# A change to a kernel

A Trainium2 kernel in raw Bass. Each change is traced through the code before it is run; then its result is given, and at the end why.

## The inputs

From the reference program:

~~~python
kernel_name = 'mk_xattn_ffn_d1_seqx_r4_e16a37'
~~~

The reference program's inputs, by name, type and shape:

~~~text
x: float32 [128, 128, 256]
ctx_1024: float32 [128, 128, 256]
L0_xattn_wq_w: float32 [256, 256]
L0_xattn_wq_b: float32 [256]
L0_xattn_wk_w: float32 [256, 256]
L0_xattn_wk_b: float32 [256]
L0_xattn_wv_w: float32 [256, 256]
L0_xattn_wv_b: float32 [256]
L0_xattn_wo_w: float32 [256, 256]
L0_xattn_wo_b: float32 [256]
L0_ffn_Wg: float32 [8, 256]
L0_ffn_ln_scale: float32 [8, 256]
L0_ffn_ln_bias: float32 [8, 256]
L0_ffn_W1: float32 [8, 256, 64]
L0_ffn_b1: float32 [8, 64]
L0_ffn_W2: float32 [8, 64, 256]
L0_ffn_b2: float32 [8, 256]
~~~

## The kernel

This version passes the check below. Parts that the changes do not touch are left out, as marked.

~~~python
from contextlib import ExitStack
import concourse.bass as bass
from concourse import mybir
F32 = mybir.dt.float32
F32R = mybir.dt.float32r
BF16 = mybir.dt.bfloat16
ALU = mybir.AluOpType
ACT = mybir.ActivationFunctionType
AX_X = mybir.AxisListType.X
P = 128
EPS = 1e-5
FAR = -float(2**30)
def at(per_group, group, k):
    return group * per_group + k
def wait(engine, semaphore, value):
    if value > 0:
        engine.wait_ge(semaphore, value)
def xattn_moe(nc, x, ctx_in, wq, bq, wk, bk, wv, bv, wo, bo, wg, ln_s, ln_b, w1, b1, w2, b2, out):
    BATCH, T, D = x.shape
    E, _, HID = w1.shape
    DH = 16
    H = D // DH
    C = D // P
    HC = H // C
    GB = 4
    GT = GB * T
    GROUPS = BATCH // GB
    UNITS = GB * C
    MC = E * HID // P
    LAST = GROUPS - 1
    EC = P // HID
# ... lines 32 to 34 left out
    NPROD = len(Q_PARTS)
    KP = NPROD * DH
    PACK = 16 * NPROD
    EP = 32
    HP = 2 * DH
    ITEMS = 10
# ... lines 41 to 43 left out
    x2_dram = nc.dram_tensor("x2_scratch", [BATCH, T, D], F32, kind="Internal").ap()
    x2_v = x2_dram.rearrange("(g b) t d -> g t b d", b=GB)
    with ExitStack() as stack:
        def sb(name, shape, dt=F32):
            return stack.enter_context(nc.sbuf_tensor(name, shape, dt))
        def sem(name):
            return stack.enter_context(nc.semaphore(name))
# ... lines 51 to 59 stand in the diff
        cols = sb("cols", [P, 3 * C + MC])
        erows = sb("erows", [3 * E, D])
        ecols = sb("ecols", [P, C, 3 * E])
        wg_pad = sb("wg_pad", [P, C, EP])
        c1 = sb("c1", [P, MC])
        bo_row = sb("bo_row", [1, D])
        bo_all = sb("bo_all", [P, D])
        b2f = sb("b2f", [3 * EP, D])
        b2r = sb("b2r", [3 * EP, D])
        b2p = sb("b2p", [3 * EP, D], BF16)
        rank = sb("rank", [P, E])
# ... lines 71 to 77 left out
        neg_half = sb("neg_half", [P, GB])
        neg_one = sb("neg_one", [P, GB])
        neg_mean = sb("neg_mean", [P, GB])
        shift = sb("shift", [P, GB])
        eps = sb("eps", [P, GB])
        xn = sb("xn", [P, GB, D])
        xT = [sb("xT" + part, [P, C, GT]) for part in ("_hi", "_lo")]
        cT = [sb("cT" + part, [P, C, GT]) for part in ("_hi", "_lo")]
        z32 = [sb("q32", [P, C, GT]), sb("k32", [P, C, GT])]
        parts = [sb("q_parts", [P, 3, C, GT], BF16), sb("k_parts", [P, 3, C, GT], BF16)]
        packed = [[sb(f"{z}_packed{n}", [P, H, GT], BF16) for n in range(2)] for z in "qk"]
        v1 = [sb(f"v{n}", [P, GB, H, HP]) for n in range(2)]
        xb = [sb(f"xb{n}", [P, GB, D]) for n in range(2)]
        negmax = [sb(f"negmax{n}", [P, HC]) for n in range(2)]
# ... lines 92 to 99 stand in the diff
        aT = [[sb(f"aT{n}{part}", [P, C, P]) for part in ("_hi", "_lo")] for n in range(2)]
        SPLIT = ((0, 0), (0, 1), (1, 0))
        def rows_of(packed_n):
            return packed_n[:, :, :].rearrange("p h t -> p (h t)").bitcast(F32).rearrange("p (m t) -> p m t", t=GT)
        hT_hi, hT_lo = ([rows_of(packed[0][n])[:, k * MC:(k + 1) * MC, :] for n in range(2)] for k in range(2))
        xhT_hi, xhT_lo = ([rows_of(packed[1][n])[:, k * C:(k + 1) * C, :] for n in range(2)] for k in range(2))
        xhT = z32
        hidden32 = [pT[m // 2][:, m % 2 * GT:(m % 2 + 1) * GT] for m in range(MC)]
        logitT = sb("logitT", [P, P])
        top = sb("top", [P, GB])
        hit = sb("hit", [P, GB, E])
        first = sb("first", [P, GB, E])
        onehot = sb("onehot", [P, GB, 3, EP], BF16)
# ... lines 113 to 116 left out
        s_ps = psum("s_ps", [P, 2 * 512])
        st_ps = psum("st_ps", [P, 2 * 512])
        pv_ps = psum("pv_ps", [P, 512])
        t_ps = psum("t_ps", [P, 512])
        pp_ps = [psum(f"pp_ps{n}", [P, 512]) for n in range(2)]
        pv = pv_ps[:].rearrange("p (h d) -> p h d", h=H)
        attnT_ps = t_ps[:, 0:D]
        maxT_ps = t_ps[0:2 * HC, D:D + P // 2].bitcast(BF16)
        def slot(m, j):
            return j * C + m
        Y_BANK = (0, 1, 0, 0)
        def y_ps(b):
            return pp_ps[Y_BANK[b]][:, 0:D]
# ... lines 130 to 139 stand in the diff
        pk = [[sem(f"{z}_packed_done{n}") for n in range(2)] for z in "qk"]
        s_bn, s_mv, s_ve, s_nm, s_rstd, s_shift, s_xn, s_xb = (sem(n) for n in (
            "bn_stats_done", "mean_var_done", "var_eps_done", "neg_mean_done", "rstd_done", "shift_done", "xn_done",
            "xb_done"))
        ld_mx = [sem(f"max_rows_loaded{n}") for n in range(2)]
        s_tl = sem("transposed_lo_done")
        s_pp, s_pe = sem("projection_in_psum"), sem("projection_kept")
        s_r, s_mid, s_lo = sem("remainder_done"), sem("mid_done"), sem("lo_done")
        s_s, s_red, s_hi, s_mp, s_mt, s_mte, s_st, s_exp, s_pv, s_rc, s_nrm = (sem(n) for n in (
            "scores_ready", "max_done", "max_hi_done", "max_parts_done", "max_transposed", "max_kept",
            "scoresT_ready", "exp_done", "pv_ready", "recip_done", "attn_normed"))
# ... lines 151 to 173 stand in the diff
            "bn_stats", "mean_var", "var_eps", "rstd1", "var2a", "var2", "var2_eps", "rstd2", "rstd12", "xhat"))
        (f_tr, f_tre, f_g, f_gk, f_oh, f_ot, f_ote, f_h, f_he, f_y, f_out) = (sem("ffn_" + n) for n in (
            "xhatT_in_psum", "xhatT_kept", "logits_ready", "routing_step", "onehot_done", "onehotT_in_psum",
            "onehotT_kept", "hidden_in_psum", "hidden_kept", "out_in_psum", "out_done"))
        f_hh, f_hl, f_xh, f_xl, f_cp = (sem("ffn_" + n) for n in (
            "hidden_hi_done", "hidden_lo_done", "xhatT_hi_done", "xhatT_lo_done", "x2_copied"))
        f_gl, f_gle = sem("ffn_logitsT_in_psum"), sem("ffn_logitsT_kept")
        GK = 5
        tr_ps = pp_ps
        h_ps = [s_ps[:, 0:512], s_ps[:, 512:1024]]
        o_ps = [st_ps[:, 0:D], st_ps[:, 512:512 + D]]
# ... lines 185 to 187 left out
        def ffn_load(sp, n):
            src = x2_v[n]
            wait(sp, f_xn, at(GB, n - 2, GB))
            wait(sp, f_cp, at(1, n - 2, 1))
            sp.dma_start(xin[n % 2][:], src).then_inc(f_ld[n % 2], 16)
        def ffn_sync(sp):
            def store(n):
                dst = out_v[n]
# ... lines 196 to 238 left out
        def ffn_act(act):
# ... lines 240 to 250 left out
            def copy(n):
                act.wait_ge(f_ld[n % 2], (n // 2 + 1) * 16)
                wait(act, f_st[n % 2], (n // 2) * 16)
                a.copy(xb[n % 2][:], xin[n % 2][:]).then_inc(f_cp, 1)
# ... lines 255 to 258 left out
            def group(n):
                keep_onehot(n)
                for m in range(MC):
# ... lines 262 to 264 left out
                    if m == 1 and n < LAST:
                        if n == 0:
                            act.wait_ge(st_x2[1], 8 * GROUPS)
                        copy(n + 1)
# ... lines 269 to 273 left out
        def ffn_stats_of(dve, n):
            v = nc.vector
            dve.wait_ge(f_ld[n % 2], (n // 2 + 1) * 16)
            for b in range(GB):
# ... lines 278 to 284 stand in the diff
            v = nc.vector
            dve.wait_ge(f_r12, at(1, n, 1))
            wait(dve, f_tr, at(C, n - 1, C))
            for b in range(GB):
                v.tensor_scalar(xn[:, b, :], xin[n % 2][:, b, :], mv[:, b, 0:1], rstd[:, b:b + 1],
                                ALU.subtract, ALU.mult).then_inc(f_xn, 1)
        def ffn_dve(dve):
# ... lines 292 to 312 left out
            def add(n, b):
# ... lines 314 to 354 left out
        def ffn_pe(pe):
            t = nc.tensor
            def turn(n, c):
                wait(pe, f_tre, at(C, n - 1, c + 1))
                for b in range(GB):
                    if c == 0:
                        pe.wait_ge(f_xn, at(GB, n, b + 1))
                    mm = t.transpose(tr_ps[c][:, b * T:(b + 1) * T], xn[:, b, c * P:(c + 1) * P], ident[:])
                mm.then_inc(f_tr, 1)
            def gate(n):
                pe.wait_ge(f_tre, at(C, n, C))
                wait(pe, f_gk, at(GK, n, 0))
                for c in range(C):
                    for b in range(GB):
                        mm = t.matmul(gT_ps[b * EP:(b + 1) * EP, :], wg_pad[:, c, :], xhT[n % 2][:, c, b * T:(b + 1) * T],
# ... lines 370 to 374 left out
            def turn_onehot(n):
                pe.wait_ge(f_gk, at(GK, n, GK))
                wait(pe, f_ote, at(1, n, 0))
                for b in range(GB):
                    mm = t.transpose(onehotT_ps[:, b * T:(b + 1) * T], onehot[:, b, :, :], ident_bf[:])
# ... lines 380 to 391 left out
            def mask(n, m):
                if m == 0:
                    pe.wait_ge(f_ote, at(1, n, 1))
                t.matmul(h_ps[m % 2], far_sel[:, EC * m:EC * (m + 1), :], offhotT[n % 2][0:E, :],
                         start=False, stop=True).then_inc(f_h, 1)
            def output(n, b):
                o = o_ps[b % 2]
                tok = slice(b * T, (b + 1) * T)
                wait(pe, f_out, at(GB, n, b - 1))
                for m in range(MC):
                    if b == 0:
                        pe.wait_ge(f_hl, at(MC, n, m + 1))
                    for k, (h, w) in enumerate(((hT_hi, w2_hi), (hT_hi, w2_lo), (hT_lo, w2_hi))):
# ... lines 405 to 410 stand in the diff
            gate(0)
            turn_logits(0)
            def group(n):
# ... lines 414 to 419 left out
                for m in range(2, MC):
# ... lines 421 to 425 left out
                for b in range(GB):
                    output(n, b)
                    if b == 1 and more:
                        gate(n + 1)
                    if b == 2 and more:
# ... lines 431 to 438 stand in the diff
            def load_x(g):
                src = x_v[g]
                wait(sp, s_xb, at(1, g - 2, 1))
                sp.dma_start(xin[g % 2][:], src).then_inc(ld_x[g % 2], 16)
            def load_c(g):
                wait(sp, s_pp, at(ITEMS, g - 1, 4))
                sp.dma_start(cin[:], c_v[g]).then_inc(ld_c, 16)
            def store_x2(g):
                dst = x2_v[g]
                wait(sp, s_x2, at(GB, g, GB))
                sp.dma_start(dst, xb[g % 2][:]).then_inc(st_x2[g % 2], 16)
            def pack(g, z, part):
                if part == 0:
                    sp.wait_ge(s_pe, at(ITEMS, g, 6 + 2 * z))
                elif part == 1:
                    sp.wait_ge(s_mid, at(2, g, z + 1))
                else:
                    sp.wait_ge(s_lo, at(2, g, z + 1))
                for i, which in enumerate((Q_PARTS, K_PARTS)[z]):
                    if which == part:
                        sp.dma_start(packed[z][g % 2][i:KP:NPROD, :, :].rearrange("d (h c) t -> d h (c t)", c=C),
                                     parts[z][:, part, :, :].rearrange("p c t -> p (c t)")).then_inc(pk[z][g % 2], 16)
            def load_max(n, u):
# ... lines 462 to 486 stand in the diff
                    pack(0, z, part)
# ... lines 488 to 494 stand in the diff
                    load_max(*later(g, 0, 2))
                if g < LAST:
                    pack(g + 1, 0, 0)
# ... lines 498 to 526 left out
            for n in range(2):
                sp.wait_ge(s_xb, GROUPS - 1 + n)
                sp.wait_ge(st_x2[n], 16)
                ffn_load(sp, n)
            store_x2(LAST)
            for n in range(2):
                sp.wait_ge(st_x2[n], 8 * GROUPS)
            ffn_sync(sp)
        @block.gpsimd
# ... lines 536 to 557 stand in the diff
                wait(pool, s_xn, at(GB, n - 1, GB))
                pool.wait_ge(s_ve, at(1, n, 1))
                g.tensor_tensor(rstd[:], ve[:], neg_half[:], ALU.pow).then_inc(s_rstd, 1)
                g.tensor_tensor(neg_mean[:], mv[:, :, 0], neg_one[:], ALU.mult).then_inc(s_nm, 1)
                pool.wait_ge(s_rstd, at(1, n, 1))
                pool.wait_ge(s_nm, at(1, n, 1))
                g.tensor_tensor(shift[:], neg_mean[:], rstd[:], ALU.mult).then_inc(s_shift, 1)
            def lo(n, z):
                pool.wait_ge(s_mid, at(2, n, z + 1))
                g.tensor_tensor(parts[z][:, 2, :, :], z32[z][:], parts[z][:, 1, :, :], ALU.subtract).then_inc(s_lo, 1)
            def residual(n):
                pool.wait_ge(s_xn, at(GB, n, GB))
                wait(pool, st_x2[n % 2], (n // 2) * 16)
                for b in range(GB):
# ... lines 572 to 582 stand in the diff
                if n + 2 <= LAST:
                    norm(n + 2)
                if n < LAST:
                    lo(n + 1, 1)
                    residual(n + 1)
# ... lines 588 to 591 left out
        def _(act):
            a = nc.scalar
            def keep_max(n, u):
                act.wait_ge(s_mt, at(UNITS, n, u + 1))
                wait(act, ld_mx[u % 2], 16 * at(UNITS // 2, n, u // 2))
                a.copy(negmaxT[u % 2][:], maxT_ps).then_inc(s_mte, 1)
# ... lines 598 to 601 left out
            def item(n, k):
                act.wait_ge(s_pp, at(ITEMS, n, k + 1))
                ps = pp_ps[k % 2]
                if k < 4:
                    last = a.copy((xT, cT)[k // 2][0][:, k % 2, :].bitcast(F32R), ps[:])
                elif k < 8:
                    z, m = (k - 4) // 2, k % 2
                    if m == 0:
                        wait(act, pk[z][(n - 1) % 2], ((n - 1) // 2 + 1) * PACK)
                    bias = cols[:, z * C + m:z * C + m + 1]
                    last = a.activation(parts[z][:, 0, m, :], ps[:], ACT.Identity, bias=bias)
                else:
                    b = 2 * (k - 8)
                    last = a.copy(v1[n % 2][:, b:b + 2, :, 0:DH],
                                  ps[:].rearrange("p (b h d) -> p b h d", b=2, d=DH))
                last.then_inc(s_pe, 1)
            def normalise(n):
                act.wait_ge(s_shift, at(1, n, 1))
                wait(act, s_pp, at(ITEMS, n - 1, 2))
                for b in range(GB):
                    a.activation(xn[:, b, :], xin[n % 2][:, b, :], ACT.Identity, bias=shift[:, b:b + 1],
                                 scale=rstd[:, b:b + 1]).then_inc(s_xn, 1)
            def keep_attn(n, b):
                act.wait_ge(s_at, at(GB, n, b + 1))
                wait(act, s_y, at(GB, n, b - 1))
                a.copy(aT[b % 2][0][:].bitcast(F32R), attnT_ps.rearrange("p (c t) -> p c t", c=C)).then_inc(s_ath, 1)
            def mid(n, z):
                act.wait_ge(s_r, at(4, n, 2 * z + 2))
                a.copy(parts[z][:, 1, :, :], z32[z][:]).then_inc(s_mid, 1)
            def exp(n, u):
# ... lines 632 to 659 stand in the diff
                more, more2 = n < LAST, n + 2 <= LAST
                for u in range(UNITS):
# ... lines 662 to 668 left out
                    if more and u == 1:
                        mid(n + 1, 0)
# ... lines 671 to 688 left out
                    if more2 and u == 5:
                        item(n + 2, 1)
                    if more2 and u == 6:
                        item(n + 2, 3)
                    if more2 and u == 7:
                        item(n + 2, 4)
# ... lines 695 to 698 left out
            keep_attn(LAST, GB - 1)
            ffn_act(act)
# ... lines 701 to 711 stand in the diff
                wait(dve, s_mv, at(GB, n - 1, b + 1))
                v.bn_stats(stats[:, b, :], xin[n % 2][:, b, :]).then_inc(s_bn, 1)
            def mean_of(n, b):
                dve.wait_ge(s_bn, at(GB, n, b + 1))
                if b == 0:
                    wait(dve, s_shift, at(1, n - 1, 1))
                v.bn_aggr(mv[:, b, :], stats[:, b, :]).then_inc(s_mv, 1)
            def remainder(n, k):
                z, m = (k - 4) // 2, k % 2
                dve.wait_ge(s_pe, at(ITEMS, n, k + 1))
                if m == 0:
                    wait(dve, s_lo, at(2, n - 1, z + 1))
                v.scalar_tensor_tensor(z32[z][:, m, :], pp_ps[m][:], cols[:, z * C + m:z * C + m + 1],
                                       parts[z][:, 0, m, :], ALU.add, ALU.subtract).then_inc(s_r, 1)
# ... lines 726 to 735 left out
            def norm(n, b):
# ... lines 737 to 739 left out
                wait(dve, s_at, at(GB, n, b))
                v.tensor_tensor(attn[:], pv[:, :, 0:DH], recip[:].unsqueeze(2).broadcast_to([P, H, DH]),
                                ALU.mult).then_inc(s_nrm, 1)
            def rest_of_attn(n, b):
                dve.wait_ge(s_ath, at(GB, n, b + 1))
                hi, lo = aT[b % 2]
                v.tensor_tensor(lo[:].bitcast(F32R), attnT_ps.rearrange("p (c t) -> p c t", c=C), hi[:],
                                ALU.subtract).then_inc(s_ate, 1)
            def lower(n, k):
                hi, lo = (xT, cT)[k // 2]
                dve.wait_ge(s_pe, at(ITEMS, n, k + 1))
                v.tensor_tensor(lo[:, k % 2, :].bitcast(F32R), pp_ps[k % 2][:], hi[:, k % 2, :],
                                ALU.subtract).then_inc(s_tl, 1)
            def residual(n, b):
                dve.wait_ge(s_y, at(GB, n, b + 1))
                if b == 0:
# ... lines 756 to 813 stand in the diff
            mean_of(2, 0)
            def group(n):
                more, more2 = n < LAST, n + 2 <= LAST
                for u in range(UNITS):
                    done = turned_at(n, u)
                    if more and u < 4:
                        remainder(n + 1, 4 + u)
# ... lines 821 to 834 left out
                    if more2 and u == 5:
                        lower(n + 2, 0)
                        lower(n + 2, 1)
                    if more2 and u == 6:
                        lower(n + 2, 2)
                    if more2 and u == 7:
# ... lines 841 to 846 stand in the diff
                        dve.wait_ge(s_pp, ITEMS * (GROUPS - 1) + 2)
                        ffn_normalise(dve, 0)
# ... lines 849 to 853 left out
            residual(LAST, GB - 2)
            norm(LAST, GB - 1)
            rest_of_attn(LAST, GB - 1)
            residual(LAST, GB - 1)
            ffn_dve(dve)
        @block.tensor
        def _(pe):
            t = nc.tensor
            def scores(n, u):
# ... lines 863 to 868 left out
                for j in range(HC):
                    mm = t.matmul(s_ps[:, j * P:(j + 1) * P], packed[0][n % 2][0:KP, slot(m, j), tok],
# ... lines 871 to 879 left out
            def turn_attn(n, b, kept):
# ... lines 881 to 883 left out
                for c in range(C):
                    mm = t.transpose(attnT_ps[:, c * P:(c + 1) * P], attn[:, c * HC:(c + 1) * HC, :], ident[:])
                mm.then_inc(s_at, 1)
            def scoresT(n, u):
# ... lines 888 to 891 left out
                for j in range(HC):
                    mm = t.matmul(st_ps[:, j * P:(j + 1) * P], packed[1][n % 2][0:KP + 2, slot(m, j), tok],
# ... lines 894 to 908 left out
            def turn_pv(n, b):
                pe.wait_ge(s_uv, at(GB, n, b + 1))
                for k in range(4):
                    mm = t.transpose(pv_ps[:, k * P:(k + 1) * P], uvT[:, k * P:(k + 1) * P], ident[:])
                mm.then_inc(s_tpv, 1)
            def project_out(n, b):
# ... lines 915 to 924 left out
                for i, j in SPLIT:
                    if i == 1:
                        pe.wait_ge(s_ate, at(GB, n, b + 1))
                    for c in range(C):
                        mm = t.matmul(y_ps(b), aT[b % 2][i][:, c, :].bitcast(F32R), woT[j][:, c, :].bitcast(F32R),
                                      start=(c == 0 and i == j), stop=(c == C - 1 and i == 1))
                mm.then_inc(s_y, 1)
            def item(n, k):
                ps = pp_ps[k % 2]
                if k == 0:
                    pe.wait_ge(s_xn, at(GB, n, GB))
                if k == 2:
                    pe.wait_ge(ld_c, at(16, n, 16))
                wait(pe, s_pe, at(ITEMS, n, k - 1))
                if 2 <= k < 6:
                    pe.wait_ge(s_tl, at(4, n, k - 1))
                if k >= 6:
                    pe.wait_ge(s_r, at(4, n, k - 5))
                if k in (0, 3, 6, 8):
                    wait(pe, s_x2, at(GB, n - 2, {0: 1, 3: 2, 6: 3, 8: 4}[k]))
                if k < 4:
                    for b in range(GB):
                        mm = t.transpose(ps[:, b * T:(b + 1) * T],
                                         (xn, cin)[k // 2][:, b, k % 2 * P:(k % 2 + 1) * P], ident[:])
                elif k < 8:
                    w, src = ((wqT, xT), (wkT, cT))[(k - 4) // 2]
                    for c in range(C):
                        for i, j in SPLIT:
                            mm = t.matmul(ps[:], w[i][:, c, k % 2 * P:(k % 2 + 1) * P].bitcast(F32R),
                                          src[j][:, c, :].bitcast(F32R),
                                          start=(c == 0 and i == j), stop=(c == C - 1 and i == 1))
                else:
                    for b in range(2):
                        tok = (2 * (k - 8) + b) * T
                        for c in range(C):
                            for i, j in SPLIT:
                                mm = t.matmul(ps[:, b * D:(b + 1) * D], cT[i][:, c, tok:tok + T].bitcast(F32R),
                                              wvT[j][:, c, :].bitcast(F32R),
                                              start=(c == 0 and i == j), stop=(c == C - 1 and i == 1))
                mm.then_inc(s_pp, 1)
            def items(n, u, which):
# ... lines 966 to 1016 stand in the diff
                turn_max(0, u)
            def even(n, u):
# ... lines 1019 to 1022 left out
                items(n, u, slice(0, 1))
# ... lines 1024 to 1059 left out
def kernel(**inputs):
# ... lines 1061 to 1066 left out
    for name in _INS:
        a = _np.ascontiguousarray(inputs[name])
        arrays[f"in_{name}_dram"] = a
        args.append(nc.dram_tensor(f"in_{name}_dram", a.shape, _mybir.dt.from_np(a.dtype), kind="ExternalInput").ap())
    shape = inputs["x"].shape
    args.append(nc.dram_tensor("out_0_dram", shape, _mybir.dt.float32, kind="ExternalOutput").ap())
# ... lines 1073 to 1075 left out
~~~

## The check

Each version is built for the chip and then run in the instruction-level simulator with its race detector on. The run must end, and the outputs must be finite and agree with the reference within bounds. A version can fail by a data race, a semaphore race, a deadlock, NaN or inf, wrong values, a read of memory that it has not written, or a refusal by the build. The simulator fills memory that was never written with NaN and refuses most reads of bytes that still belong to an earlier tile.

## Change 1, to the kernel above

~~~diff
--- before.py
+++ after.py
@@ -51,9 +51,11 @@
         ident = sb("ident", [P, P])
         ident_bf = sb("ident_bf", [P, P], BF16)
         ones_row = sb("ones_row", [1, P])
+        ones_bf = sb("ones_bf", [P, P], BF16)
         far_sel = sb("far_sel", [E, MC * EC, HID], BF16)
         wqT, wkT, wvT, woT = ([sb(n + part, [P, C, D]) for part in ("_hi", "_lo")] for n in ("wqT", "wkT", "wvT", "woT"))
         w1_hi, w1_lo = (sb(n, [P, C, E, HID]) for n in ("w1_hi", "w1_lo"))
+        w_chunk = sb("w_chunk", [P, 512])
         w2_hi, w2_lo = (sb(n, [P, MC, D]) for n in ("w2_hi", "w2_lo"))
         rows = sb("rows", [3 * C + MC, P])
         rows_h = sb("rows_h", [2 * C, P])
@@ -92,8 +94,8 @@
         negmax_p = [sb(f"negmax_p{n}", [P, 2 * HC], BF16) for n in range(2)]
         negmaxT = [sb(f"negmaxT{n}", [2 * HC, P], BF16) for n in range(2)]
         pT = [sb(f"pT{n}", [P, HC * P]) for n in range(2)]
-        w1s = pT[1][:].rearrange("p (c e h) -> p c e h", c=C, e=E)
-        w2s = pT[0][:].rearrange("p (m d) -> p m d", m=MC)
+        w_in = [pT[k // 2][:, k % 2 * 512:(k % 2 + 1) * 512].rearrange("p (c d) -> p c d", c=C) for k in range(4)]
+        w1_raw = pT[1][:].rearrange("p (c e h) -> p c e h", c=C, e=E)
         recip = sb("recip", [P, H])
         uvT = sb("uvT", [P, 512])
         attn = sb("attn", [P, H, DH])
@@ -130,10 +132,16 @@
         def later(n, u, units):
             n, u = n + (u + units) // UNITS, (u + units) % UNITS
             return (n, u) if n <= LAST else None
-        s_small, s_w, s_wf = sem("small_loaded"), sem("weights_loaded"), sem("ffn_weights_loaded")
+        s_w = [sem(f"weight{k}_loaded") for k in range(4)]
+        s_rows, s_small, s_b2 = sem("bias_rows_loaded"), sem("small_loaded"), sem("b2_loaded")
+        s_w1, s_wf = sem("ffn_w1_loaded"), sem("ffn_weight_chunk_loaded")
         s_const, s_wt, s_wtc = sem("constants"), sem("weight_transposed"), sem("weight_kept")
-        s_b2z, s_wl, s_pad, s_bo = (sem(n) for n in ("b2_cleared", "weight_lo_done", "pad_rows_cleared", "bo_kept"))
-        s_set, s_pc = sem("dve_setup"), sem("pool_constant_step")
+        s_b2z, s_wl, s_pad, s_bo = (sem(n) for n in ("b2_cleared", "weight_lo_done", "one_rows_loaded", "bo_kept"))
+        s_pc, s_ones, s_vone = sem("pool_constant_step"), sem("ones_done"), sem("v_ones_done")
+        s_rowT, s_cols, s_erowT, s_ecols = (sem(n) for n in (
+            "bias_rows_transposed", "bias_columns_kept", "expert_rows_transposed", "expert_columns_kept"))
+        s_c1T, s_c1, s_boT, s_ffw = (sem(n) for n in (
+            "ffn_bias_in_psum", "ffn_bias_kept", "bo_in_psum", "ffn_weights_step"))
         s_rowh = sem("bias_rows_by_head")
         ld_x, ld_c = [sem(f"x_loaded{n}") for n in range(2)], sem("ctx_loaded")
         st_x2 = [sem(f"x2_stored{n}") for n in range(2)]
@@ -151,23 +159,26 @@
         s_uv, s_tpv = sem("pvT_kept"), sem("pv_transposed")
         s_at, s_ath, s_ate = sem("attn_transposed"), sem("attnT_hi_done"), sem("attnT_kept")
         s_y, s_x2 = sem("wo_ready"), sem("x2_done")
-        CONSTS = 4 + E + 1 + 2 + 1 + 1
-        SETUP_DVE = C + 7 + 4
+        CONSTS = 2 + E + 1
+        FFW = 17
+        FFW_FREE = (0, 3, 6, 8)
         SLICES = [((1, 5),), ((1, 6),), ((1, 7),), ((1, 8),), ((1, 9),), ((2, 0), (2, 1)), ((2, 2), (2, 3)), ((2, 4),)]
         def turned_at(n, u):
             n, b = (n, u // 2 - 1 - (u + 1) % 2) if u > 2 else (n - 1, GB - 2 + (u + 1) // 2)
             return (n, b) if n >= 0 else None
         NR = 3 * C + MC
+        def ffn_chunk(k, part):
+            if k < C:
+                return (w1_hi, w1_lo)[part][:, k, :, :].rearrange("p e h -> p (e h)")
+            return (w2_hi, w2_lo)[part][:, 2 * (k - C):2 * (k - C) + 2, :].rearrange("p m d -> p (m d)")
         def by_head(t):
             return t.rearrange("p c (m d h) -> p (c m) h d", m=C, h=HC)
-        def in_bank(ps, by_heads):
-            return ps[:].rearrange("p (k h d) -> p k h d", k=C * C, h=HC) if by_heads else ps[:]
-        weight_banks = []
-        for dst in (wqT, wkT):
-            weight_banks.append((by_head(dst[0][:]).bitcast(F32R), C * D, True))
-        for dst in (wvT, woT):
-            weight_banks.append((dst[0][:].rearrange("p c d -> p (c d)").bitcast(F32R), C * D, False))
-        BANKS = len(weight_banks) + 2
+        def in_bank(k):
+            return weight_banks[k].rearrange("p (k h d) -> p k h d", k=C * C, h=HC) if k < 2 else weight_banks[k]
+        def weight_part(k, part):
+            w = (wqT, wkT, wvT, woT)[k][part][:]
+            return by_head(w) if k < 2 else w.rearrange("p c d -> p (c d)")
+        weight_banks = [s_ps[:, 0:512], s_ps[:, 512:1024], st_ps[:, 0:512], st_ps[:, 512:1024]]
         f_ld = [sem(f"ffn_x2_loaded{n}") for n in range(2)]
         f_st = [sem(f"ffn_out_stored{n}") for n in range(2)]
         (f_bn, f_mv, f_v1, f_r1, f_v2, f_v3, f_v4, f_r2, f_r12, f_xn) = (sem("ffn_" + n) for n in (
@@ -278,7 +289,7 @@
                 v.bn_stats(stats[:, b, :], xin[n % 2][:, b, :]).then_inc(f_bn, 1)
             for b in range(GB):
                 count = at(GB, n, b + 1)
-                dve.wait_ge(s_const, 1)
+                dve.wait_ge(s_b2z, 2)
                 dve.wait_ge(f_bn, count)
                 v.bn_aggr(mv[:, b, :], stats[:, b, :]).then_inc(f_mv, 1)
         def ffn_normalise(dve, n):
@@ -405,6 +416,8 @@
                         t.matmul(o, h[n % 2][:, m, tok].bitcast(F32R), w[:, m, :].bitcast(F32R),
                                  start=(m == 0 and k == 0), stop=False)
                 t.matmul(o, onehotT[n % 2][:, tok], b2p[:], start=False, stop=True).then_inc(f_y, 1)
+            pe.wait_ge(s_const, CONSTS)
+            pe.wait_ge(s_ffw, FFW)
             pe.wait_ge(s_x2, GROUPS * GB)
             for c in range(C):
                 turn(0, c)
@@ -431,8 +444,6 @@
                         turn_logits(n + 1)
             for n in range(GROUPS):
                 group(n)
-        def set_one_rows(engine, n):
-            engine.memset(packed[1][n][KP:KP + 2, :, :].rearrange("p h t -> p (h t)"), 1.0).then_inc(s_pad, 1)
         block = stack.enter_context(nc.Block())
         @block.sync
         def _(sp):
@@ -462,25 +473,30 @@
                 tok = slice(u // C * T, (u // C + 1) * T)
                 sp.wait_ge(s_mte, at(UNITS, n, u + 1))
                 sp.dma_start(packed[0][n % 2][KP:KP + 2, u % C:H:C, tok], negmaxT[u % 2][:]).then_inc(ld_mx[u % 2], 16)
-            for v, t in ((wq, xn[:, 0:C, :]), (wk, xn[:, C:2 * C, :]),
-                         (wv, z32[0][:, 0, :].rearrange("p (c d) -> p c d", c=C)),
-                         (wo, z32[0][:, 1, :].rearrange("p (c d) -> p c d", c=C))):
-                sp.dma_start(t, v.rearrange("(c p) d -> p c d", p=P)).then_inc(s_w, 16)
+            def load_weight(k):
+                sp.dma_start(w_in[k], (wq, wk, wv, wo)[k].rearrange("(c p) d -> p c d", p=P)).then_inc(s_w[k], 16)
             load_x(0)
             load_c(0)
+            load_weight(0)
+            load_weight(1)
             for n, v in enumerate((bq, bk, bv)):
-                sp.dma_start(rows[n * C:(n + 1) * C, :], v.rearrange("(c p) -> c p", p=P)).then_inc(s_small, 16)
-            sp.dma_start(rows[3 * C:3 * C + MC, :], b1.rearrange("(m e) h -> m (e h)", e=EC)).then_inc(s_small, 16)
+                sp.dma_start(rows[n * C:(n + 1) * C, :], v.rearrange("(c p) -> c p", p=P)).then_inc(s_rows, 16)
+            sp.dma_start(rows[3 * C:3 * C + MC, :], b1.rearrange("(m e) h -> m (e h)", e=EC)).then_inc(s_rows, 16)
+            load_weight(2)
+            load_weight(3)
+            load_x(1)
             for n, v in enumerate((wg, ln_s, ln_b)):
                 sp.dma_start(erows[n * E:(n + 1) * E, :], v).then_inc(s_small, 16)
             sp.dma_start(bo_row[:], bo.rearrange("(a d) -> a d", a=1)).then_inc(s_small, 16)
+            sp.wait_ge(s_ones, 1)
+            for n in range(2):
+                sp.dma_start(packed[1][n][KP:KP + 2, :, :].rearrange("p h t -> p (h t)"), ones_bf[:]).then_inc(s_pad, 16)
+            sp.wait_ge(s_wt, 4)
+            for c in range(C):
+                sp.dma_start(w1_raw[:, c, :, :], w1[:, c * P:(c + 1) * P, :].rearrange("e p h -> p e h")).then_inc(s_w1, 16)
             sp.wait_ge(s_b2z, 1)
             for k in range(3):
-                sp.dma_start(b2f[k * EP:k * EP + E, :], b2).then_inc(s_small, 16)
-            for c in range(C):
-                sp.dma_start(w1s[:, c, :, :], w1[:, c * P:(c + 1) * P, :].rearrange("e p h -> p e h")).then_inc(s_wf, 16)
-            sp.dma_start(w2s, w2.rearrange("e h d -> (e h) d").rearrange("(m p) d -> p m d", p=P)).then_inc(s_wf, 16)
-            load_x(1)
+                sp.dma_start(b2f[k * EP:k * EP + E, :], b2).then_inc(s_b2, 16)
             load_c(1)
             for part in range(3):
                 for z in range(2):
@@ -488,7 +504,17 @@
             load_x(2)
             for u in range(2):
                 load_max(0, u)
+            def load_chunk(k):
+                wait(sp, s_ffw, FFW_FREE[k])
+                if k < C:
+                    sp.dma_start(w_chunk[:].rearrange("p (e h) -> p e h", h=HID),
+                                 w1[:, k * P:(k + 1) * P, :].rearrange("e p h -> p e h")).then_inc(s_wf, 16)
+                else:
+                    half = w2.rearrange("e h d -> (e h) d").rearrange("(m p) d -> p m d", p=P)[:, 2 * (k - C):2 * (k - C) + 2, :]
+                    sp.dma_start(w_chunk[:].rearrange("p (m d) -> p m d", d=D), half).then_inc(s_wf, 16)
             def group(g):
+                if 1 <= g <= 4:
+                    load_chunk(g - 1)
                 if g + 2 <= LAST:
                     load_c(g + 2)
                 if later(g, 0, 2):
@@ -536,22 +562,17 @@
         def _(pool):
             g = nc.gpsimd
             g.memset(ident[:], 0.0).then_inc(s_pc, 1)
-            g.memset(far_sel[:], 0.0).then_inc(s_pc, 1)
-            g.memset(neg_half[:], -0.5).then_inc(s_const, 1)
-            g.memset(eps[:], EPS).then_inc(s_const, 1)
-            g.memset(neg_one[:], -1.0).then_inc(s_const, 1)
-            g.memset(ones_row[:], 1.0).then_inc(s_const, 1)
-            for e in range(E):
-                g.memset(rank[:, e:e + 1], float(E - e)).then_inc(s_const, 1)
-            pool.wait_ge(s_pc, 2)
+            g.memset(neg_half[:], -0.5).then_inc(s_pc, 1)
+            g.memset(eps[:], EPS).then_inc(s_pc, 1)
+            g.memset(neg_one[:], -1.0).then_inc(s_pc, 1)
+            pool.wait_ge(s_pc, 4)
             g.affine_select(out=ident[:], in_=ident[:], compare_op=ALU.not_equal, fill=1.0, base=0,
                             pattern=[[-1, P]], channel_multiplier=1).then_inc(s_pc, 1)
-            g.affine_select(out=far_sel[:], in_=far_sel[:], compare_op=ALU.not_equal, fill=-FAR, base=0,
-                            pattern=[[-1, MC * EC], [0, HID]], channel_multiplier=1).then_inc(s_const, 1)
-            for n in range(2):
-                g.memset(v1[n][:], 1.0).then_inc(s_const, 1)
-            pool.wait_ge(s_pc, 3)
+            g.memset(ones_bf[:], 1.0).then_inc(s_ones, 1)
+            pool.wait_ge(s_pc, 5)
             g.tensor_copy(ident_bf[:], ident[:]).then_inc(s_const, 1)
+            g.memset(ones_row[:], 1.0).then_inc(s_const, 1)
+            g.memset(far_sel[:], 0.0).then_inc(s_pc, 1)
             def norm(n):
                 pool.wait_ge(s_mv, at(GB, n, GB))
                 g.tensor_tensor(ve[:], mv[:, :, 1], eps[:], ALU.add).then_inc(s_ve, 1)
@@ -572,11 +593,18 @@
                     last = g.tensor_tensor(xb[n % 2][:, b, :], xin[n % 2][:, b, :], bo_all[:], ALU.add)
                 last.then_inc(s_xb, 1)
             norm(0)
-            pool.wait_ge(s_bo, 1)
-            residual(0)
+            g.memset(v1[0][:, :, :, DH:HP], 1.0).then_inc(s_vone, 1)
             norm(1)
             for z in range(2):
                 lo(0, z)
+            g.memset(v1[1][:, :, :, DH:HP], 1.0).then_inc(s_vone, 1)
+            pool.wait_ge(s_bo, 1)
+            residual(0)
+            for e in range(E):
+                g.memset(rank[:, e:e + 1], float(E - e)).then_inc(s_const, 1)
+            pool.wait_ge(s_pc, 6)
+            g.affine_select(out=far_sel[:], in_=far_sel[:], compare_op=ALU.not_equal, fill=-FAR, base=0,
+                            pattern=[[-1, MC * EC], [0, HID]], channel_multiplier=1).then_inc(s_const, 1)
             def group(n):
                 if n < LAST:
                     lo(n + 1, 0)
@@ -632,28 +660,38 @@
                 act.wait_ge(s_st, at(UNITS, n, u + 1))
                 wait(act, s_pv, at(UNITS, n, u - 1))
                 a.activation(pT[u % 2][:], st_ps[:], ACT.Exp, scale=DH ** -0.5).then_inc(s_exp, 1)
-            for k, (dst, width, by_heads) in enumerate(weight_banks):
+            def keep_weight(k):
                 act.wait_ge(s_wt, k + 1)
-                a.copy(dst, in_bank(pp_ps[k % 2], by_heads)).then_inc(s_wtc, 1)
-            act.wait_ge(s_small, 16 * 11)
+                a.copy(weight_part(k, 0).bitcast(F32R), in_bank(k)).then_inc(s_wtc, 1)
+            keep_weight(0)
+            normalise(0)
+            keep_weight(1)
+            act.wait_ge(s_rows, 16 * 4)
             a.copy(rows_h[:].rearrange("r (d h) -> r d h", h=HC),
                    rows[0:2 * C, :].rearrange("r (h d) -> r d h", h=HC)).then_inc(s_rowh, 1)
-            act.wait_ge(s_wt, 5)
-            a.copy(cols[:, 0:2 * C], pp_ps[0][:, NR:NR + 2 * C])
-            a.copy(cols[:, 2 * C:NR], pp_ps[0][:, 2 * C:NR]).then_inc(s_wtc, 1)
-            act.wait_ge(s_wt, 6)
-            a.copy(ecols[:].rearrange("p c e -> p (c e)"), pp_ps[1][:, 0:C * 3 * E]).then_inc(s_wtc, 1)
-            act.wait_ge(s_bo, 1)
-            normalise(0)
-            for k in range(ITEMS):
-                item(0, k)
-                if k == 6:
-                    mid(0, 0)
-                    normalise(1)
+            item(0, 0)
+            item(0, 1)
+            keep_weight(2)
+            keep_weight(3)
+            act.wait_ge(s_rowT, 1)
+            a.copy(cols[:, 0:2 * C], pv_ps[:, NR:NR + 2 * C])
+            a.copy(cols[:, 2 * C:NR], pv_ps[:, 2 * C:NR]).then_inc(s_cols, 1)
+            item(0, 2)
+            item(0, 3)
+            act.wait_ge(s_cols, 1)
+            item(0, 4)
+            item(0, 5)
+            normalise(1)
+            item(0, 6)
+            mid(0, 0)
+            item(0, 7)
+            act.wait_ge(s_erowT, 1)
+            a.copy(ecols[:].rearrange("p c e -> p (c e)"), t_ps[:, 0:C * 3 * E]).then_inc(s_ecols, 1)
+            item(0, 8)
             mid(0, 1)
+            item(0, 9)
             for k in range(5):
                 item(1, k)
-            act.wait_ge(s_set, SETUP_DVE)
             for u in range(2):
                 keep_max(0, u)
             def group(n):
@@ -701,11 +739,6 @@
         @block.vector
         def _(dve):
             v = nc.vector
-            step = [0]
-            def setup(ins):
-                step[0] += 1
-                ins.then_inc(s_set, 1)
-                dve.wait_ge(s_set, step[0])
             def stats_of(n, b):
                 if b == 0:
                     dve.wait_ge(ld_x[n % 2], (n // 2 + 1) * 16)
@@ -756,58 +789,78 @@
                     dve.wait_ge(s_xb, at(1, n, 1))
                 xr = xb[n % 2][:, b, :]
                 v.tensor_tensor(xr, xr, y_ps(b), ALU.add).then_inc(s_x2, 1)
+            def lower_weight(k):
+                dve.wait_ge(s_wtc, k + 1)
+                v.tensor_tensor(weight_part(k, 1).bitcast(F32R), in_bank(k), weight_part(k, 0),
+                                ALU.subtract).then_inc(s_wl, 1)
+            def ffn_weights(n, u):
+                last = slice(2 * EP, 3 * EP)
+                if n in (1, 2) and u == 4:
+                    full = w_chunk[:].rearrange("p (e h) -> p e h", h=HID)
+                    dve.wait_ge(s_wf, 16 * n)
+                    v.tensor_tensor(full, full, ecols[:, n - 1, E:2 * E].unsqueeze(2).broadcast_to([P, E, HID]),
+                                    ALU.mult).then_inc(s_ffw, 1)
+                elif n in (1, 2, 3, 4) and u == 5:
+                    dve.wait_ge(s_wf, 16 * n)
+                    wait(dve, s_ffw, FFW_FREE[n - 1] + (n < 3))
+                    v.tensor_copy(ffn_chunk(n - 1, 0).bitcast(F32R), w_chunk[:]).then_inc(s_ffw, 1)
+                elif n in (1, 2, 3, 4) and u == 6:
+                    wait(dve, s_ffw, FFW_FREE[n - 1] + (n < 3) + 1)
+                    v.tensor_tensor(ffn_chunk(n - 1, 1).bitcast(F32R), w_chunk[:], ffn_chunk(n - 1, 0),
+                                    ALU.subtract).then_inc(s_ffw, 1)
+                elif n == 5 and u == 0:
+                    v.memset(wg_pad[:].rearrange("p c e -> p (c e)"), 0.0).then_inc(s_ffw, 1)
+                elif n == 5 and u == 1:
+                    dve.wait_ge(s_ffw, FFW - 6)
+                    v.tensor_copy(wg_pad[:, :, 0:E], ecols[:, :, 0:E]).then_inc(s_ffw, 1)
+                elif n == 5 and u == 2:
+                    dve.wait_ge(s_b2, 16 * 3)
+                    v.tensor_copy(b2p[:], b2f[:]).then_inc(s_ffw, 1)
+                elif n == 5 and u == 3:
+                    dve.wait_ge(s_ffw, FFW - 4)
+                    v.tensor_tensor(b2r[:], b2f[:], b2p[:], ALU.subtract).then_inc(s_ffw, 1)
+                elif n == 5 and u in (4, 5):
+                    part = slice((u - 3) * EP, (u - 2) * EP)
+                    dve.wait_ge(s_ffw, FFW - 3)
+                    v.tensor_copy(b2p[part, :], b2r[part, :]).then_inc(s_ffw, 1)
+                elif n == 5 and u == 6:
+                    dve.wait_ge(s_ffw, FFW - 1)
+                    v.tensor_tensor(b2p[last, :], b2r[last, :], b2p[last, :], ALU.subtract).then_inc(s_ffw, 1)
             v.memset(b2f[:], 0.0).then_inc(s_b2z, 1)
-            v.memset(onehot[:].rearrange("p b k e -> p (b k e)"), 0.0).then_inc(s_const, 1)
-            set_one_rows(v, 0)
-            for k, w in enumerate((wqT, wkT, wvT, woT)):
-                dve.wait_ge(s_wtc, k + 1)
-                if k < 2:
-                    v.tensor_tensor(by_head(w[1][:]).bitcast(F32R), in_bank(pp_ps[k % 2], True),
-                                    by_head(w[0][:]), ALU.subtract).then_inc(s_wl, 1)
-                else:
-                    v.tensor_tensor(w[1][:].rearrange("p c d -> p (c d)").bitcast(F32R), pp_ps[k % 2][:],
-                                    w[0][:].rearrange("p c d -> p (c d)"), ALU.subtract).then_inc(s_wl, 1)
+            v.memset(onehot[:].rearrange("p b k e -> p (b k e)"), 0.0).then_inc(s_b2z, 1)
             for b in range(GB):
                 stats_of(0, b)
             for b in range(GB):
                 mean_of(0, b)
-            dve.wait_ge(s_wt, BANKS + 1)
-            dve.wait_ge(s_wtc, BANKS)
-            for m in range(MC):
-                for e in range(EC):
-                    r = slice(e * HID, (e + 1) * HID)
-                    v.tensor_tensor(c1[r, m:m + 1], pp_ps[0][r, EC * m + e:EC * m + e + 1],
-                                    cols[r, 3 * C + m:3 * C + m + 1], ALU.add)
-            dve.wait_ge(s_wt, BANKS + 2)
-            v.tensor_copy(bo_all[:], pp_ps[1][:, 0:D]).then_inc(s_bo, 1)
+            lower_weight(0)
+            lower_weight(1)
+            lower(0, 0)
+            lower(0, 1)
+            lower_weight(2)
+            lower_weight(3)
+            lower(0, 2)
+            lower(0, 3)
+            dve.wait_ge(s_cols, 1)
+            remainder(0, 4)
+            remainder(0, 5)
             for b in range(GB):
                 stats_of(1, b)
             for b in range(GB):
                 mean_of(1, b)
-            for k in range(4):
-                lower(0, k)
-            for k in range(4, 8):
-                remainder(0, k)
-            for c in range(C):
-                ls = ecols[:, c, E:2 * E].unsqueeze(2).broadcast_to([P, E, HID])
-                setup(v.tensor_tensor(w1s[:, c, :, :], w1s[:, c, :, :], ls, ALU.mult))
-            for full, upper, rest in ((w1s.rearrange("p c e h -> p (c e h)"), w1_hi[:].rearrange("p c e h -> p (c e h)"),
-                                  w1_lo[:].rearrange("p c e h -> p (c e h)")),
-                                 (w2s.rearrange("p m d -> p (m d)"), w2_hi[:].rearrange("p m d -> p (m d)"),
-                                  w2_lo[:].rearrange("p m d -> p (m d)"))):
-                setup(v.tensor_copy(upper.bitcast(F32R), full))
-                setup(v.tensor_tensor(rest.bitcast(F32R), full, upper, ALU.subtract))
-            setup(v.memset(wg_pad[:].rearrange("p c e -> p (c e)"), 0.0))
-            setup(v.tensor_copy(wg_pad[:, :, 0:E], ecols[:, :, 0:E]))
-            setup(v.tensor_copy(b2p[:], b2f[:]))
-            setup(v.tensor_tensor(b2r[:], b2f[:], b2p[:], ALU.subtract))
-            for k in (1, 2):
-                setup(v.tensor_copy(b2p[k * EP:(k + 1) * EP, :], b2r[k * EP:(k + 1) * EP, :]))
-            r = slice(2 * EP, 3 * EP)
-            setup(v.tensor_tensor(b2p[r, :], b2r[r, :], b2p[r, :], ALU.subtract))
-            set_one_rows(v, 1)
-            for k in range(4):
+            remainder(0, 6)
+            remainder(0, 7)
+            dve.wait_ge(s_boT, 1)
+            v.tensor_copy(bo_all[:], t_ps[:, 0:D]).then_inc(s_bo, 1)
+            for k in range(3):
                 lower(1, k)
+            dve.wait_ge(s_c1T, 1)
+            for m in range(MC):
+                for e in range(EC):
+                    r = slice(e * HID, (e + 1) * HID)
+                    last = v.tensor_tensor(c1[r, m:m + 1], pv_ps[r, EC * m + e:EC * m + e + 1],
+                                           cols[r, 3 * C + m:3 * C + m + 1], ALU.add)
+            last.then_inc(s_c1, 1)
+            lower(1, 3)
             for u in range(2):
                 maxima(0, u)
             stats_of(2, 0)
@@ -841,6 +894,7 @@
                         lower(n + 2, 3)
                     if done and u % 2 == 0:
                         residual(*done)
+                    ffn_weights(n, u)
                     if not more and u == 5:
                         ffn_stats_of(dve, 0)
                     if not more and u == 6:
@@ -966,51 +1020,60 @@
                 for ahead, k in SLICES[u][which]:
                     if n + ahead <= LAST:
                         item(n + ahead, k)
-            pe.wait_ge(s_pc, 3)
-            pe.wait_ge(s_w, 16 * 4)
-            sources = [xn[:, 0:C, :], xn[:, C:2 * C, :], z32[0][:, 0, :].rearrange("p (c d) -> p c d", c=C),
-                       z32[0][:, 1, :].rearrange("p (c d) -> p c d", c=C)]
-            for k, w in enumerate(sources):
-                if k >= 2:
-                    pe.wait_ge(s_wtc, k - 1)
-                    pe.wait_ge(s_wl, k - 1)
+            def turn_weight(k):
+                pe.wait_ge(s_w[k], 16)
                 for ci in range(C):
                     for co in range(C):
-                        mm = t.transpose(pp_ps[k % 2][:, ci * D + co * P:ci * D + (co + 1) * P],
-                                         w[:, co, ci * P:(ci + 1) * P], ident[:])
+                        mm = t.transpose(weight_banks[k][:, ci * D + co * P:ci * D + (co + 1) * P],
+                                         w_in[k][:, co, ci * P:(ci + 1) * P], ident[:])
                 mm.then_inc(s_wt, 1)
-            pe.wait_ge(s_wtc, 3)
+            pe.wait_ge(s_pc, 5)
+            for k in range(4):
+                turn_weight(k)
+            pe.wait_ge(s_rows, 16 * 4)
+            t.transpose(pv_ps[:, 0:NR], rows[:], ident[0:NR, 0:NR])
+            pe.wait_ge(s_rowh, 1)
+            t.transpose(pv_ps[:, NR:NR + 2 * C], rows_h[:], ident[0:2 * C, 0:2 * C]).then_inc(s_rowT, 1)
+            for k in range(4):
+                item(0, k)
+            pe.wait_ge(s_wl, 1)
+            item(0, 4)
+            item(0, 5)
+            pe.wait_ge(s_small, 16 * 4)
+            for c in range(C):
+                mm = t.transpose(t_ps[:, c * 3 * E:(c + 1) * 3 * E], erows[:, c * P:(c + 1) * P],
+                                 ident[0:3 * E, 0:3 * E])
+            mm.then_inc(s_erowT, 1)
+            pe.wait_ge(s_wl, 2)
+            item(0, 6)
+            item(0, 7)
             pe.wait_ge(s_wl, 3)
-            pe.wait_ge(s_small, 16 * 11)
-            pe.wait_ge(s_rowh, 1)
-            t.transpose(pp_ps[0][:, 0:NR], rows[:], ident[0:NR, 0:NR])
-            t.transpose(pp_ps[0][:, NR:NR + 2 * C], rows_h[:], ident[0:2 * C, 0:2 * C]).then_inc(s_wt, 1)
-            pe.wait_ge(s_wtc, 4)
+            item(0, 8)
+            item(0, 9)
+            item(1, 0)
+            item(1, 1)
             pe.wait_ge(s_wl, 4)
+            pe.wait_ge(s_cols, 1)
+            pe.wait_ge(s_ecols, 1)
+            pe.wait_ge(s_const, 2)
             for c in range(C):
-                mm = t.transpose(pp_ps[1][:, c * 3 * E:(c + 1) * 3 * E], erows[:, c * P:(c + 1) * P],
-                                 ident[0:3 * E, 0:3 * E])
-            mm.then_inc(s_wt, 1)
-            pe.wait_ge(s_wtc, 6)
-            pe.wait_ge(s_const, CONSTS)
-            pe.wait_ge(s_wf, 16 * 3)
+                for part in range(2):
+                    t.matmul(t_ps[:, 0:D], cols[:, 2 * C + c:2 * C + c + 1].broadcast_to([P, P]), woT[part][:, c, :],
+                             start=(c == 0 and part == 0), stop=False)
+            t.matmul(t_ps[:, 0:D], ones_row[:], bo_row[:], start=False, stop=True).then_inc(s_boT, 1)
+            item(1, 2)
+            item(1, 3)
+            pe.wait_ge(s_w1, 16 * 2)
             for m in range(MC):
                 for c in range(C):
-                    mm = t.matmul(pp_ps[0][:, EC * m:EC * (m + 1)], w1s[:, c, EC * m:EC * (m + 1), :],
+                    mm = t.matmul(pv_ps[:, EC * m:EC * (m + 1)], w1_raw[:, c, EC * m:EC * (m + 1), :],
                                   ecols[:, c, 2 * E + EC * m:2 * E + EC * (m + 1)], start=(c == 0), stop=(c == C - 1))
-            mm.then_inc(s_wt, 1)
-            for c in range(C):
-                for part in range(2):
-                    t.matmul(pp_ps[1][:, 0:D], cols[:, 2 * C + c:2 * C + c + 1].broadcast_to([P, P]), woT[part][:, c, :],
-                             start=(c == 0 and part == 0), stop=False)
-            t.matmul(pp_ps[1][:, 0:D], ones_row[:], bo_row[:], start=False, stop=True).then_inc(s_wt, 1)
+            mm.then_inc(s_c1T, 1)
+            item(1, 4)
+            pe.wait_ge(s_pad, 16 * 2)
+            pe.wait_ge(s_vone, 2)
             pe.wait_ge(s_bo, 1)
-            for k in range(ITEMS):
-                item(0, k)
-            for k in range(5):
-                item(1, k)
-            pe.wait_ge(s_set, SETUP_DVE)
-            pe.wait_ge(s_pad, 2)
+            pe.wait_ge(s_c1, 1)
             for u in range(2):
                 scores(0, u)
             for u in range(2):
~~~

### Trace

1. The hunks, in the diff's order.
   - Buffers: adds `ones_bf` [128,128] BF16 and `w_chunk` [128,512] F32; `w_in[k]` are four 512-column halves of `pT`, and `w1_raw` is `pT[1]`.
   - Semaphores: `s_w[0..3]`, `s_rows`, `s_b2`, `s_w1`, `s_ones`, `s_vone`, `s_rowT`, `s_cols`, `s_erowT`, `s_ecols`, `s_c1T`, `s_c1`, `s_boT`, `s_ffw`; `s_set` goes.
   - Constants and helpers: `CONSTS = 2 + E + 1`, `FFW = 17`, `weight_banks` on the four banks of `s_ps`/`st_ps`.
   - FFN: the DVE wait becomes `s_b2z` 2; PE waits `s_const`, `s_ffw`.
   - Sync: reordered loads, one rows written by DMA, `load_chunk` in groups 1 to 4.
   - Pool: constants split; `v1` ones written only in `DH:HP`.
   - ACT, DVE, PE: prologues interleaved with items; `ffn_weights(n, u)` added in the DVE group.

2. Sizes. `D` is 256, `C` 2, `HC` 8, `UNITS` 8. `s_ps` and `st_ps` take two banks each, and `pv_ps`, `t_ps`, `pp_ps` four more, so eight in all. `w_in[k]` is 512 = 2*256 columns, as its rearrange asks. SBUF grows by 2048 + 256 bytes per partition; declarations are left out, so the total cannot be formed. That remains a small risk.

3. Does `w1_raw` overwrite weights not yet transposed? It covers `w_in[2]` and `w_in[3]`. Sync does `sp.wait_ge(s_wt, 4)` first, and each `turn_weight` raises `s_wt` on its last transpose; the Trainium skill's TensorE page says matmuls complete in program order. Closed. `exp` later overwrites `pT` behind `s_st`, raised by PE matmuls issued after the c1 matmuls.

4. Weight banks. `keep_weight(k)` waits `s_wt` k+1; `lower_weight(k)` waits `s_wtc` k+1, so ACT and DVE never read one bank together. `scores` and `scoresT` follow PE's `pe.wait_ge(s_wl, 4)`. Items 4, 6, 8 follow `s_wl` 1, 2, 3, giving wq, wk, wv both hi and lo; wo is read after 4.

5. Pool counters. `s_pc`: ident, neg_half, eps, neg_one make 4; wait 4; affine_select makes 5; the far_sel memset comes after the wait for 5 and makes 6, and its affine_select waits 6. `s_const`: ident_bf 1, ones_row 2, E ranks, far_sel: 2 + E + 1. PE waits 2 before `ones_row` and ident_bf use. Can the rank or far_sel be read early? `far_sel` is read in `mask`, after `pe.wait_ge(s_const, CONSTS)`. The DVE readers of `rank` are left out; logits can only be ready behind that same PE wait. The old wait was also on PE, so its removal from the prologue exposes nothing printed.

6. Small loads. Rows: 3 + 1 DMAs, 64 waited. `s_small`: three erows plus `bo_row`, 64. `s_b2`: three, 48 waited. `s_w1`: two, 32. `s_pad`: two, 32. Each wait asks the full sum, which the DMA page requires. `b2f` is cleared first: sync waits `s_b2z` 1, and the memset of `b2f` is the first DVE increment.

7. Does the one-row DMA fit? Destination [2, 16*512] = 16384 elements, source 128*128 = 16384. The shapes differ, but `pack` already sends [128,1024] into [16,8,1024] and `load_max` [16,128] into [2,8,128]. Here the last dimensions, 8192 and 128, differ too, which those do not show. Both sides are contiguous per partition and all values are 1.0, so any split gives the right bytes. The Trainium skill does not say what the builder demands of the shapes; no printed line refuses it.

8. Prologue order, hunting a cycle. PE: four turns, rows, then `s_rowh`. ACT reaches `rows_h` after keep 0, `normalise(0)` (`s_shift` 1 from Pool norm(0), from DVE `mean_of(0)`, from `ld_x[0]`) and keep 1. No dependence on later PE. PE items 0, 1 then need `s_xn` 4; item 2 needs `s_tl` 1, from DVE `lower(0,0)` after `lower_weight(1)`, with `s_wtc` 2 already given. ACT items 0, 1 precede keeps 2, 3, matching DVE `lower(0,1)`, then `lower_weight(2)`.
   PE item 4: `s_tl` 3, from `lower(0,2)` behind ACT item 2. Item 6: `s_r` 1. ACT item 5, then `normalise(1)` needs `s_shift` 2, from DVE `mean_of(1)`, which follows `remainder(0,5)` behind ACT item 5. No cycle. Item 8: `s_r` 3 from `remainder(0,6)`, behind ACT item 6.

9. Second half. PE items (1,0), (1,1): `s_pe` 9 and 10. The bo matmuls wait `s_ecols`, given by ACT before item 8. DVE waits `s_boT`, then `lower(1,0)` gives `s_tl` 5 for item (1,2), `lower(1,1)` 6 for (1,3), `lower(1,2)` 7 for (1,4). Between, `s_c1T` comes after item (1,3), which needs only 6. `lower(1,3)` waits `s_pe` 14, from ACT. `ld_c` 32 comes from `load_c(1)`, behind `s_pp` 4. ACT item (1,4) needs the q packs, behind `s_lo` 1, behind `mid(0,0)`. Sync then reaches `load_x(2)`, needing `s_xb` 1, which Pool gives after `s_bo`. All advance.

10. `pv_ps` and `t_ps`. The c1 matmuls write `pv_ps` after `s_cols`, DVE reads after `s_c1T`, PE reuses after `s_c1`. `t_ps` goes erows, `s_ecols`, bo, `s_boT`, then `s_bo`. In each c1 column group start falls on c = 0 and the group finishes before the next starts; clearing bits leaves data. `cols` is two ACT copies with the increment on the second; ACT is strict FIFO.

11. `v1`. Pool's `v1[0]` ones lie between norm(0) and norm(1), and ACT has waited on norm(1)'s `s_shift` before item 8. `v1[1]` is covered by PE's `s_vone` 2 before group 0, whose `s_pp` ACT needs for item (1,8). The bytes are disjoint as well.

12. Chunks. Group 1: u4 scales (1), u5 hi waits 1 (2), u6 lo waits 2 (3). Group 2: 4 to 6. Groups 3 and 4: 8, 10. Group 5: memset 11, copy waits 11, b2p 13, b2r waits 13 gives 14, two copies wait 14 give 16, the last waits 16 gives 17. `FFW_FREE` (0,3,6,8) is each chunk's release, so only one chunk is in flight. Could sync group 2 stall DVE? It waits `s_ffw` 3, from DVE (1,6), whose `lower(3,2)` uses `load_c(3)` issued in sync group 1. `ecols` reaches DVE through `s_boT`, behind PE's `s_ecols`. PE reads nothing of `w1_hi`, `w2_hi` or `wg_pad` before 17.

13. Does group 5 exist? `GROUPS` is `BATCH // GB`, 128 // 4 = 32. With fewer than six groups `s_ffw` would stop short of 17 and PE would hang; nothing printed shows so few.

14. Removed waits. ACT's `s_set` guarded DVE's use of `pT`; DVE no longer touches it there. ACT's `s_bo` before `normalise` goes too; `xn` no longer holds weights, which now live in `pT`. `ffn_stats_of` waits `s_b2z` 2, given early by DVE itself.

15. No fault was found. The riskiest new access is `w1_raw` over `w_in[2]` and `w_in[3]`, closed by `sp.wait_ge(s_wt, 4)`. Residual doubts are the one-row DMA's shapes and the SBUF total. The version should pass.

Verdict before the run: it passes the check (chance of passing: 78 in 100).

### Result

The version passed the check. It also gave the right result on a Trainium2 chip.

## Why change 1 passed

A near version deadlocked:

~~~text
DeadlockException: Deadlock detected!
simulate(): machine quiescent with 29 timeline(s) still parked — deadlock:
  core 0 I-100: parked on SemWait { wait: SyncWait { sync_type: semaphore, id: 158, ant_name: Some("max_kept"), wait_mode: sem_ge_imm, wait_value: Some(1), wait_reg: None }, receive_overhead_ns: 0 }
  core 0 I-13165: parked on SemWait { wait: SyncWait { sync_type: semaphore, id: 147, ant_name: Some("transposed_lo_done"), wait_mode: sem_ge_imm, wait_value: Some(5), wait_reg: None }, receive_overhead_ns: 29 }
[cut]
~~~

From that version to this one:

~~~diff
--- before.py
+++ after.py
@@ -160,5 +160,5 @@
         s_at, s_ath, s_ate = sem("attn_transposed"), sem("attnT_hi_done"), sem("attnT_kept")
         s_y, s_x2 = sem("wo_ready"), sem("x2_done")
-        CONSTS = 3 + E + 1 + 1
+        CONSTS = 2 + E + 1
         FFW = 17
         FFW_FREE = (0, 3, 6, 8)
@@ -290,5 +290,5 @@
             for b in range(GB):
                 count = at(GB, n, b + 1)
-                dve.wait_ge(s_const, 1)
+                dve.wait_ge(s_b2z, 2)
                 dve.wait_ge(f_bn, count)
                 v.bn_aggr(mv[:, b, :], stats[:, b, :]).then_inc(f_mv, 1)
@@ -828,5 +828,5 @@
                     v.tensor_tensor(b2p[last, :], b2r[last, :], b2p[last, :], ALU.subtract).then_inc(s_ffw, 1)
             v.memset(b2f[:], 0.0).then_inc(s_b2z, 1)
-            v.memset(onehot[:].rearrange("p b k e -> p (b k e)"), 0.0).then_inc(s_const, 1)
+            v.memset(onehot[:].rearrange("p b k e -> p (b k e)"), 0.0).then_inc(s_b2z, 1)
             for b in range(GB):
                 stats_of(0, b)
@@ -852,4 +852,6 @@
             dve.wait_ge(s_boT, 1)
             v.tensor_copy(bo_all[:], t_ps[:, 0:D]).then_inc(s_bo, 1)
+            for k in range(3):
+                lower(1, k)
             dve.wait_ge(s_c1T, 1)
             for m in range(MC):
@@ -859,6 +861,5 @@
                                            cols[r, 3 * C + m:3 * C + m + 1], ALU.add)
             last.then_inc(s_c1, 1)
-            for k in range(4):
-                lower(1, k)
+            lower(1, 3)
             for u in range(2):
                 maxima(0, u)
~~~

The place most easily broken is the prologue handoff between Vector and TensorE. PE runs `item(1, 2)` and `item(1, 3)` before the c1 matmuls. `item` waits `pe.wait_ge(s_tl, at(4, n, k - 1))`, so it needs 5 and then 6. The four `lower(0, k)` calls give only 4, so 5 must come from `lower(1, 0)`. This version puts `for k in range(3): lower(1, k)` ahead of `dve.wait_ge(s_c1T, 1)`, which supplies 5, 6 and 7. Item (1,4) needs 7, and `lower(1, 3)` can follow.

The near version waited on `s_c1T` first. PE raises that only after item (1,3), so Vector and PE waited on each other. The message prints PE's side: I-13165 parked on `transposed_lo_done` at 5. Vector's own line is cut, so its parking on `ffn_bias_in_psum` is likely rather than shown. I-100 on `max_kept` 1 fits `load_max(0, 0)`, a downstream wait: sync had passed `load_x(2)`, so Vector had already given `s_bo`.

The rule comes from the code: each engine runs its stream in order, and a wait must not stand before the increment its own producer needs. The move of the `onehot` increment from `s_const` to `s_b2z` does not bear on this deadlock.

The trace in hindsight. The forecast was right. Step 9 decided it: it placed `lower(1,0)` after `s_boT`, counted `s_tl` 5, 6 and 7, and noted that `s_c1T` "comes after item (1,3), which needs only 6". That is the pair the near version reversed, though step 15 ranked `w1_raw` as riskiest instead.



Step 5 left the `rank` readers to lines not printed; steps 2 and 7 left the SBUF total and the one-row DMA's shapes open. The pass settles in the simulator that the build accepts both, and that `s_ffw` reaches 17, so there are at least six groups. The chip run gave the right result.

To carry over. When a prologue's setup work is interleaved with pipeline items, count for each wait on one engine whether the engine that must meet it needs an increment that the waiting engine issues only afterwards.
